# A change to a kernel

A Trainium2 kernel in raw Bass. Each change is traced through the code before it is run; then its result is given, and at the end why.

## The inputs

The reference program's inputs, by name, type and shape:

~~~text
x: float32 [6250, 256]
src: int32 [100000]
dst: int32 [100000]
L0_gnn_W: float32 [8, 256, 32]
L0_gnn_a_src: float32 [8, 32, 1]
L0_gnn_a_dst: float32 [8, 32, 1]
L0_ffn_gate_w: float32 [256, 16]
L0_ffn_gate_b: float32 [16]
L0_ffn_w1: float32 [16, 256, 512]
L0_ffn_b1: float32 [16, 512]
L0_ffn_w2: float32 [16, 512, 256]
L0_ffn_b2: float32 [16, 256]
L0_ffn_gamma: float32 [256]
L0_ffn_beta: float32 [256]
~~~

## The kernel

This version passes the check below. Parts that the changes do not touch are left out, as marked.

~~~python
from contextlib import ExitStack
import concourse.bass as bass
from concourse import mybir
from concourse.alu_op_type import AluOpType as ALU
ACT = mybir.ActivationFunctionType
AXIS_FREE = mybir.AxisListType.X
F32 = mybir.dt.float32
I32 = mybir.dt.int32
U32 = mybir.dt.uint32
P = 128
NODES = 6250
EDGES = 100000
HEADS, F_IN, F_OUT = 8, 256, 32
EXPERTS, HIDDEN, TOP_K = 16, 512, 2
LN_EPS = 1e-5
SUM_EPS = 1e-10
SLOPE = 0.2
FAR_BELOW = -1e30
EXP_TOP = 80.0
TILES = -(-NODES // P)
LAST_ROWS = NODES - (TILES - 1) * P
CHUNKS = -(-EDGES // P)
GROUP = 8
GROUPS = -(-(CHUNKS + TILES - 1) // GROUP)
STEPS = GROUPS * GROUP
STEP_BLOCKS = -(-STEPS // P)
ROW = F_IN + HEADS
AD = HEADS + 1
BATCH = 7
BATCHES = TILES // BATCH
SLOT_TILES = (NODES * TOP_K + EXPERTS * (P - 1)) // P
BLOCKS = EXPERTS * TILES
NO_ROW = 1 << 20
KC = F_IN // P
FC = HIDDEN // P
assert TILES % BATCH == 0 and SLOT_TILES <= P and ROW <= 512
class Marks:
    def __init__(self):
        self.at = {}
    def put(self, name, sem, value):
        assert name not in self.at, name
        self.at[name] = (sem, value)
class Queue:
    def __init__(self, marks, sem):
        self.marks, self.sem, self.count, self.items = marks, sem, 0, []
    def do(self, emit, name=None):
        if name is not None:
            self.count += 1
            self.marks.put(name, self.sem, self.count)
        self.items.append(("do", emit, self.sem if name is not None else None))
    def dma(self, emit, counter, name):
        counter[1] += 16
        if name is not None:
            self.marks.put(name, counter[0], counter[1])
        self.items.append(("dma", emit, counter[0]))
    def wait(self, *names):
        for name in names:
            self.items.append(("wait", name, None))
    def emit(self, eng):
        passed = {}
        for kind, what, sem in self.items:
            if kind == "wait":
                s, value = self.marks.at[what]
                if passed.get(s.name, 0) < value:
                    eng.wait_ge(s, value)
                    passed[s.name] = value
            else:
                ins = what(eng)
                if sem is not None:
                    ins.then_inc(sem, 16 if kind == "dma" else 1)
def build_program(nc, x, src, dst, w_gnn, a_src, a_dst, gate_w, gate_b, w1, b1, w2, b2, gamma, beta, out):
    ctx = ExitStack()
    with ctx:
        ctx.enter_context(nc.allow_non_contiguous_dma(reason="one dst per chunk, few and small"))
        def sb(name, shape, dt=F32):
            return ctx.enter_context(nc.sbuf_tensor(name, shape, dt))
        def dram(name, shape, dt=F32):
            return nc.dram_tensor(name, shape, dt, kind="Internal").ap()
        def sem(name):
            return ctx.enter_context(nc.semaphore(name))
        def counter(name):
            return [sem(name), 0]
        node_rows = dram("node_rows", [TILES * P, ROW])
# ... lines 84 to 87 left out
        src_pad = dram("src_pad", [CHUNKS * P], I32)
        dst_pad = dram("dst_pad", [CHUNKS * P], I32)
# ... lines 90 to 95 left out
        w1_sb = region0[:, :]
        w2_sb = region1[:, :]
        acc = region1[:, 0:TILES * ROW]
        acc_t = acc.rearrange("p (t c) -> p t c", c=ROW)
        over_chunks = region1[:, 0:10 * CHUNKS].rearrange("p (n c) -> p n c", c=CHUNKS)
        first_bc, delta_bc, iota_chunk, junk = [over_chunks[:, n, :] for n in range(4)]
# ... lines 102 to 105 left out
        def next_behind(parts, width):
            nonlocal behind
            behind += width
            return region1[0:parts, behind - width:behind]
        rows_i = next_behind(P, 4 * P).rearrange("p (s m) -> p s m", m=P).bitcast(I32)
        rows_f = next_behind(P, 4 * P).rearrange("p (s m) -> p s m", m=P)
# ... lines 112 to 116 left out
        dloc = region3[:, 0:STEPS]
        src_idx = region3[:, STEPS:2 * STEPS].bitcast(U32)
# ... lines 119 to 122 left out
        cut = [0, TILES * EXPERTS, TILES * 8, TILES * 8, (TILES + 1) * EXPERTS]
# ... lines 124 to 131 left out
        ident = sb("ident", [P, P])
        before = sb("before", [P, P])
        ones = sb("ones", [P, P])
        kcol_i = sb("kcol_i", [P, STEP_BLOCKS], I32)
        kcol = sb("kcol", [P, STEP_BLOCKS])
        step_c = sb("step_c", [P, STEP_BLOCKS])
        step_ci = sb("step_ci", [P, STEP_BLOCKS], U32)
        step_d = sb("step_d", [P, STEP_BLOCKS])
        step_t = sb("step_t", [P, STEP_BLOCKS])
        step_t128 = sb("step_t128", [P, STEP_BLOCKS])
        step_tc = sb("step_tc", [P, STEP_BLOCKS])
        tile_row = sb("tile_row", [1, STEP_BLOCKS * P], I32)
        tfirst = sb("tfirst", [1, GROUPS])
# ... lines 145 to 194 left out
        bank = [ctx.enter_context(nc.psum_tensor(f"bank{i}", [P, 512], F32)) for i in range(8)]
        marks = Marks()
        V = Queue(marks, sem("vector_done"))
        S = Queue(marks, sem("scalar_done"))
        T = Queue(marks, sem("tensor_done"))
        G = Queue(marks, sem("pool_done"))
        D = Queue(marks, sem("sync_done"))
        def copy_s(out_, in_):
            return lambda e: e.activation(out_, in_, ACT.Copy)
        ld = {n: counter(f"ld_{n}") for n in ("dstcopy", "srccopy", "ends", "wg", "gate", "b1")}
# ... lines 205 to 262 left out
        V.do(lambda e: e.tensor_copy(iota_col[:, :], iota_col_i[:, :]))
        V.do(lambda e: e.tensor_copy(kcol[:, :], kcol_i[:, :]))
        V.do(lambda e: e.tensor_copy(iota_chunk, junk.bitcast(I32)), "iota_f")
        V.wait("iota_f")
        V.do(lambda e: e.tensor_scalar(ident[:, :], iota_row[:, :], iota_col[:, :], None, ALU.is_equal))
        V.do(lambda e: e.tensor_scalar(before[:, :], iota_row[:, :], iota_col[:, :], None, ALU.is_gt))
        V.do(lambda e: e.memset(ones[:, :], 1.0), "consts")
        V.do(lambda e: e.tensor_scalar(row_ok[:, :], iota_col[:, :], float(LAST_ROWS), None, ALU.is_lt))
        V.do(lambda e: e.memset(tile_base[:, :, HEADS:AD], 1.0))
        V.do(lambda e: e.memset(neg_max[:, 0:1], -FAR_BELOW))
# ... lines 273 to 280 left out
        V.do(lambda e: e.scalar_tensor_tensor(row_b[:, :], row_b[:, :], 1.0, row_a[:, :], ALU.add,
                                              ALU.subtract), "t2")
        V.wait("t2")
        V.do(lambda e: e.tensor_tensor_scan(row_c[:, :], row_d[:, :], row_b[:, :], 0.0, ALU.mult, ALU.add),
             "t3")
        V.wait("t3")
        V.do(lambda e: e.tensor_tensor(row_c[:, :], row_c[:, :], row_b[:, :], ALU.subtract), "t4")
        V.wait("t4")
        V.do(lambda e: e.tensor_tensor(row_d[:, :], row_a[:, :], row_c[:, :], ALU.subtract), "t5")
        T.wait("consts", "t5")
        for n, row in enumerate((row_c, row_d)):
            for b in range(2):
                lo, hi = b * 512, min(CHUNKS, b * 512 + 512)
                T.do(lambda e, n=n, b=b, row=row, lo=lo, hi=hi: e.matmul(
                    bank[2 * n + b][:, 0:hi - lo], ones[0:1, :], row[:, lo:hi], start=True, stop=True),
                    ("chunk_bc", n, b))
        for n, to in enumerate((first_bc, delta_bc)):
            for b in range(2):
                lo, hi = b * 512, min(CHUNKS, b * 512 + 512)
                S.wait(("chunk_bc", n, b))
                S.do(copy_s(to[:, lo:hi], bank[2 * n + b][:, 0:hi - lo]), ("chunk_sb", n, b))
        V.wait(("chunk_sb", 1, 1))
        for b in range(STEP_BLOCKS):
            V.do(lambda e, b=b: e.tensor_scalar(junk, first_bc, kcol[:, b:b + 1], 0.0, ALU.is_le, ALU.add,
                                                accum_out=step_c[:, b:b + 1]), ("count", b))
            V.wait(("count", b))
        V.do(lambda e: e.tensor_scalar(step_c[:, :], step_c[:, :], -1.0, None, ALU.add), "step_c")
        V.wait("step_c")
        V.do(lambda e: e.tensor_copy(step_ci[:, :], step_c[:, :]), "step_ci")
        for b in range(STEP_BLOCKS):
            V.do(lambda e, b=b: e.scalar_tensor_tensor(junk, iota_chunk, step_c[:, b:b + 1], delta_bc,
                                                       ALU.is_equal, ALU.mult,
                                                       accum_out=step_d[:, b:b + 1]), ("delta", b))
            V.wait(("delta", b))
        V.do(lambda e: e.tensor_tensor(step_t[:, :], step_d[:, :], kcol[:, :], ALU.add), "step_t")
        V.wait("step_t")
        V.do(lambda e: e.tensor_scalar(step_t128[:, :], step_t[:, :], float(P), None, ALU.mult))
        V.do(lambda e: e.tensor_scalar(step_tc[:, :], step_t[:, :], float(TILES - 1), None, ALU.min), "step_tc")
        T.wait("step_tc", ("chunk_sb", 1, 1))
        for n, col in enumerate((step_tc, step_t)):
            for b in range(STEP_BLOCKS):
                T.do(lambda e, n=n, b=b, col=col: e.transpose(
                    bank[2 * n + b // 4][0:1, (b % 4) * P:(b % 4 + 1) * P], col[:, b:b + 1], ident[:, :]),
                    ("tile_tr", n, b))
        V.wait(("tile_tr", 0, STEP_BLOCKS - 1))
        V.do(lambda e: e.tensor_copy(tile_row[:, 0:512], bank[0][0:1, :]))
        V.do(lambda e: e.tensor_copy(tile_row[:, 512:STEP_BLOCKS * P], bank[1][0:1, 0:STEP_BLOCKS * P - 512]),
             "tile_row")
        V.wait(("tile_tr", 1, STEP_BLOCKS - 1))
        half = 512 // GROUP
        V.do(lambda e: e.tensor_copy(tfirst[:, 0:half], bank[2][0:1, 0:512:GROUP]))
        V.do(lambda e: e.tensor_copy(tfirst[:, half:GROUPS], bank[3][0:1, 0:(GROUPS - half) * GROUP:GROUP]),
             "tfirst")
        rows_d = [counter(f"rows_dma{i}") for i in range(4)]
        for b in range(STEP_BLOCKS):
            if b == 0:
                G.wait("step_ci", "src_pad", "dst_pad")
            for n, table in enumerate((src_pad, dst_pad)):
                slot = 2 * (b % 2) + n
                if b >= 2:
                    G.wait(("rows_f", b - 2, n))
                G.dma(lambda e, b=b, slot=slot, table=table: e.indirect_dma_start(
                    rows_i[:, slot, :], None, table.rearrange("(c e) -> c e", e=P),
                    bass.IndirectOffsetOnAxis(step_ci[:, b:b + 1], 0)), rows_d[slot], ("rows", b, n))
        G.wait(("delta", STEP_BLOCKS - 1), "tfirst", ("chunk_bc", 1, 1), "table0")
        G.do(lambda e: e.memset(acc, 0.0), "acc0")
        for b in range(STEP_BLOCKS):
            for n in range(2):
                slot = 2 * (b % 2) + n
                V.wait(("rows", b, n))
                if b >= 2:
                    V.wait(("rows_tr", b - 2, n))
                if n == 0:
                    V.do(lambda e, slot=slot: e.tensor_copy(rows_f[:, slot, :], rows_i[:, slot, :]),
                         ("rows_f", b, n))
                else:
                    V.do(lambda e, slot=slot, b=b: e.tensor_scalar(
                        rows_f[:, slot, :], rows_i[:, slot, :], step_t128[:, b:b + 1], None, ALU.subtract),
                        ("rows_f", b, n))
                T.wait(("rows_f", b, n))
                if b >= 2:
                    T.wait(("rows_sb", b - 2, n))
                elif b == 0:
                    T.wait("tfirst")
                T.do(lambda e, slot=slot: e.transpose(bank[slot][:, 0:P], rows_f[:, slot, :], ident[:, :]),
                     ("rows_tr", b, n))
                w = min(P, STEPS - b * P)
                to = (src_idx, dloc)[n][:, b * P:b * P + w]
                S.wait(("rows_tr", b, n))
                S.do(copy_s(to, bank[slot][:, 0:w]), ("rows_sb", b, n))
        tmp_a = region2[:, 7 * 1024:7 * 1024 + F_IN]
        for c in range(KC):
            for n in range(2):
                V.wait("wg")
                V.do(lambda e, c=c, n=n: e.tensor_tensor(tmp_a, w_cat[:, c, 0:F_IN], a_bc[:, n, :], ALU.mult),
                     ("wa", c, n))
                V.wait(("wa", c, n))
# ... lines 378 to 383 left out
        s_buf = region2[:, 2048:3072].rearrange("p (s f) -> p s f", f=F_IN)
        h_buf = region2[:, 3072:3072 + 8 * ROW].rearrange("p (s c) -> p s c", c=ROW)
        h_out = [counter(f"h_out{i}") for i in range(2)]
        s_out = [counter(f"s_out{i}") for i in range(4)]
        def var_plus_eps(tag, t0, n):
            V.wait((tag, "aggr", t0 + n - 1))
            V.do(lambda e: e.tensor_scalar(var_eps[:, t0:t0 + n], mean_var[:, t0:t0 + n, 1], LN_EPS, None,
                                           ALU.add), (tag, "var_eps", t0))
        def root(tag, t0, n):
            S.wait((tag, "var_eps", t0))
            S.do(lambda e: e.activation(std[:, t0:t0 + n], var_eps[:, t0:t0 + n], ACT.Sqrt), (tag, "std", t0))
        def var_std(tag, t0, n):
            var_plus_eps(tag, t0, n)
            root(tag, t0, n)
        def inv_std(tag, t0, n, rstd=rstd):
            V.wait((tag, "std", t0))
            V.do(lambda e: e.reciprocal(rstd[:, t0:t0 + n], std[:, t0:t0 + n]), (tag, "rstd", t0))
        def rstd_of(tag, t0, n):
            var_std(tag, t0, n)
            inv_std(tag, t0, n)
        def stats_of(tag, t, tile_ap):
            k = t % BATCH
            V.do(lambda e: e.bn_stats(stats[:, k, :], tile_ap), (tag, "stats", t))
            V.wait((tag, "stats", t))
            V.do(lambda e: e.bn_aggr(mean_var[:, t, :], stats[:, k, :]), (tag, "aggr", t))
        def many_stats(tag, t0, tile_ap):
            for t in range(t0, t0 + BATCH + 1):
                if t < t0 + BATCH:
                    V.do(lambda e, t=t: e.bn_stats(stats[:, t % BATCH, :], tile_ap(t)), (tag, "stats", t))
                if t > t0:
                    V.wait((tag, "stats", t - 1))
                    V.do(lambda e, t=t: e.bn_aggr(mean_var[:, t - 1, :], stats[:, (t - 1) % BATCH, :]),
                         (tag, "aggr", t - 1))
        H_GROUP = 4
        def a_stats(q):
            V.wait(("x", q))
            many_stats("A", q * BATCH, lambda t: x_all[:, t, :])
            rstd_of("A", q * BATCH, BATCH)
        a_stats(0)
        T.wait(("w_cat", KC - 1, 1))
        for t in range(TILES):
            q, s4 = t // BATCH, t % 4
            if t % BATCH == 3 and q + 1 < BATCHES:
                a_stats(q + 1)
            if t >= 4:
                V.wait(("A_tr", t - 4), ("A_s", t - 4))
            V.wait(("A", "rstd", q * BATCH))
            V.do(lambda e, t=t, s4=s4: e.tensor_scalar(
                xn_buf[:, s4, :], x_all[:, t, :], mean_var[:, t, 0:1], rstd[:, t:t + 1], ALU.subtract,
                ALU.mult), ("A_xn", t))
            G.wait(("A_xn", t))
            if t >= 4:
                G.wait(("s_out", t - 4))
            G.do(lambda e, t=t, s4=s4: e.tensor_tensor(s_buf[:, s4, :], x_all[:, t, :], xn_buf[:, s4, :],
                                                       ALU.add), ("A_s", t))
            D.wait(("A_s", t))
            D.dma(lambda e, t=t, s4=s4: e.dma_start(x_plus_xn[t * P:(t + 1) * P, :], s_buf[:, s4, :]),
                  s_out[s4], ("s_out", t))
            T.wait(("A_xn", t))
            if t == 0:
                T.wait(("rows_sb", STEP_BLOCKS - 1, 1))
            if t >= 2:
                T.wait(("A_xt", t - 2))
            for c in range(KC):
                T.do(lambda e, t=t, c=c, s4=s4: e.transpose(
                    bank[t % 2][:, c * P:(c + 1) * P], xn_buf[:, s4, c * P:(c + 1) * P], ident[:, :]),
                    ("A_tr", t) if c == KC - 1 else None)
            S.wait(("A_tr", t))
            if t >= 4:
                S.wait(("A_mm", t - 4))
            S.do(copy_s(xt_buf[:, s4, :], bank[t % 2][:, 0:F_IN]), ("A_xt", t))
            def a_matmul(t):
                s4 = t % 4
                T.wait(("A_xt", t))
                if t >= 2:
                    T.wait(("A_h", t - 2), ("A_ad", t - 2))
                for c in range(KC):
                    T.do(lambda e, t=t, c=c, s4=s4: e.matmul(
                        bank[2 + t % 2][:, 0:ROW + HEADS], xt_buf[:, s4, c * P:(c + 1) * P], w_cat[:, c, :],
                        start=(c == 0), stop=(c == KC - 1)), ("A_mm", t) if c == KC - 1 else None)
                s8 = t % 8
                S.wait(("A_mm", t))
                if t >= 8 and t % H_GROUP == 0:
                    S.wait(("h_out", t // H_GROUP - 2))
                S.do(copy_s(h_buf[:, s8, :], bank[2 + t % 2][:, 0:ROW]), ("A_h", t))
                S.do(copy_s(tile_base[:, t, 0:HEADS], bank[2 + t % 2][:, ROW:ROW + HEADS]), ("A_ad", t))
                if t % H_GROUP == H_GROUP - 1 or t == TILES - 1:
                    g = t // H_GROUP
                    n = t % H_GROUP + 1
                    D.wait(("A_h", t))
                    D.dma(lambda e, g=g, n=n: e.dma_start(
                        node_rows[g * H_GROUP * P:(g * H_GROUP + n) * P, :].rearrange("(t p) c -> p t c", p=P),
                        h_buf[:, (g % 2) * H_GROUP:(g % 2) * H_GROUP + n, :]), h_out[g % 2], ("h_out", g))
            if t >= 1:
                a_matmul(t - 1)
        a_matmul(TILES - 1)
        H_OUTS = (TILES - 1) // H_GROUP + 1
        T.wait("b1", ("A_h", TILES - 1), ("A_ad", TILES - 1))
        for f in range(FC):
            T.do(lambda e, f=f: e.transpose(bank[7][:, f * EXPERTS:(f + 1) * EXPERTS],
                                            b1_rows[:, f * P:(f + 1) * P], ident[0:EXPERTS, 0:EXPERTS]),
                 ("b1_tr", f))
        S.wait(("b1_tr", FC - 1))
        S.do(copy_s(b1_col[:, :, :].rearrange("p c e -> p (c e)"), bank[7][:, 0:FC * EXPERTS]), "b1_col")
        w1_ld = counter("ld_w1")
        D.wait(("A_xn", TILES - 1), ("A_s", TILES - 1))
        for e0 in range(0, EXPERTS, 4):
            for c in range(KC):
                D.dma(lambda e, e0=e0, c=c: e.dma_start(
                    w1_sb.rearrange("p (x c f) -> p x c f", c=KC, f=HIDDEN)[:, e0:e0 + 4, c, :],
                    w1[e0:e0 + 4, c * P:(c + 1) * P, :].rearrange("x p f -> p x f")), w1_ld,
                    "w1" if e0 + 4 == EXPERTS and c == KC - 1 else None)
        slot_at = [region2[:, i * GROUP * ROW:(i + 1) * GROUP * ROW] for i in range(3)]
        fourth = TILES * ROW + 8 * P
        slot_at.append(region1[:, fourth:fourth + GROUP * ROW])
        gathered = [v.rearrange("p (j c) -> p j c", c=ROW) for v in slot_at]
        SLOTS = len(gathered)
        row_in = [counter(f"row_in{i}") for i in range(SLOTS)]
        for g in range(GROUPS):
            if g == 0:
                for i in (H_OUTS - 2, H_OUTS - 1):
                    G.wait(("h_out", i))
                G.wait(("rows_sb", STEP_BLOCKS - 1, 0))
                for t in range(TILES - 4, TILES):
                    G.wait(("s_out", t))
# ... lines 509 to 511 left out
            if g >= SLOTS:
                G.wait(("agg", g - SLOTS, GROUP - 1))
            for j in range(GROUP):
                k = g * GROUP + j
                G.dma(lambda e, g=g, j=j, k=k: e.indirect_dma_start(
                    gathered[g % SLOTS][:, j, :], None, node_rows,
                    bass.IndirectOffsetOnAxis(src_idx[:, k:k + 1], 0)), row_in[g % SLOTS],
                    ("row_in", g) if j == GROUP - 1 else None)
        TR_BANKS, Z_BANKS, M_BANK, AGG_BANKS = (0, 1), (2, 3), 4, (5, 6, 7)
        def b_onehot(g, js):
            if g >= GROUPS:
                return
            if g == 0:
                V.wait(("rows_sb", STEP_BLOCKS - 1, 1))
            if g >= 3:
                V.wait(("agg", g - 3, GROUP - 1))
            for j in js:
                k = g * GROUP + j
                V.do(lambda e, g=g, j=j, k=k: e.tensor_scalar(
                    onehot[:, (g % 3) * GROUP + j, :], iota_row[:, :], dloc[:, k:k + 1], None, ALU.is_equal),
                    ("onehot", g, j) if j % 4 == 3 else None)
        def b_transposes(g, halves=(0, 1)):
            for half in halves:
                T.wait(("onehot", g, half * 4 + 3))
                if g >= 1:
                    T.wait(("oh_t", g - 1, half))
                for j in range(half * 4, half * 4 + 4):
                    T.do(lambda e, g=g, j=j, half=half: e.transpose(
                        bank[TR_BANKS[half]][:, (j % 4) * P:(j % 4 + 1) * P],
                        onehot[:, (g % 3) * GROUP + j, :], ident[:, :]),
                        ("oh_tr", g, half) if j % 4 == 3 else None)
                S.wait(("oh_tr", g, half))
                if g >= 1:
                    S.wait(("ad_mm", g - 1))
                S.do(copy_s(onehot_t[:, half * 4:half * 4 + 4, :].rearrange("p s m -> p (s m)"),
                            bank[TR_BANKS[half]][:, :]), ("oh_t", g, half))
        def b_attn_dst(g):
            T.wait(("oh_t", g, 1))
            if g == 0:
                T.wait("tile_row", "inits", ("A_ad", TILES - 1))
            if g >= 2:
                T.wait(("z_add", g - 2), ("cap", g - 2))
            def emit(e, g=g):
                _, tiles = nc.values_load_multi_w_load_instructions(
                    tile_row[0:1, g * GROUP:(g + 1) * GROUP], engines=[mybir.EngineType.PE], min_val=0,
                    max_val=TILES - 1, skip_runtime_bounds_check_because="the value was clamped on chip")
                flat = tile_base[:, :, :].rearrange("p t c -> p (t c)")
                for j in range(GROUP):
                    ins = e.matmul(bank[Z_BANKS[g % 2]][:, j * AD:(j + 1) * AD], onehot_t[:, j, :],
                                   flat[:, bass.ds(tiles[j] * AD, AD)], start=True, stop=True)
                return ins
            T.do(emit, ("ad_mm", g))
            S.wait(("ad_mm", g))
            if g >= 2:
                S.wait(("z_cap", g - 2))
            S.do(lambda e, g=g: e.activation(
                cap[:, g % 2, :],
                bank[Z_BANKS[g % 2]][:, 0:GROUP * AD].rearrange("p (j c) -> p j c", c=AD)[:, :, HEADS],
                ACT.Copy, bias=FAR_BELOW, scale=-2.0 * FAR_BELOW), ("cap", g))
# ... lines 571 to 592 left out
        def b_max_tr(g):
            T.wait(("zmax", g))
            if g >= 1:
                T.wait(("gmax", g - 1))
            T.do(lambda e: e.transpose(bank[M_BANK][0:1, 0:P], zmax[:, g % 2:g % 2 + 1], ident[:, :]),
                 ("max_tr", g))
        def b_max(g):
            V.wait(("max_tr", g))
            V.do(lambda e: e.tensor_reduce(gmax[:, g % 2:g % 2 + 1], bank[M_BANK][0:1, 0:P], AXIS_FREE,
                                           ALU.max), ("gmax", g))
            V.wait(("gmax", g))
            V.do(lambda e: e.tensor_tensor(run_max[:, g + 1:g + 2], run_max[:, g:g + 1],
                                           gmax[:, g % 2:g % 2 + 1], ALU.max), ("run_max", g))
        def b_max_bc(g):
            T.wait(("run_max", g))
            if g >= 1:
                T.wait(("neg_max", g - 1))
            T.do(lambda e: e.matmul(bank[M_BANK][:, P + 8:P + 9], ones[0:1, :], run_max[:, g + 1:g + 2],
                                    start=True, stop=True), ("max_bc", g))
        def b_exp(g):
            S.wait(("max_bc", g))
            S.do(lambda e: e.activation(neg_max[:, g + 1:g + 2], bank[M_BANK][:, P + 8:P + 9], ACT.Copy,
                                        scale=-1.0), ("neg_max", g))
            S.wait(("neg_max", g), ("z_cap", g))
            S.do(lambda e: e.activation(gathered[g % SLOTS][:, :, F_IN:ROW], z[:, g % 2, :, :], ACT.Exp,
                                        bias=neg_max[:, g + 1:g + 2]), ("p", g))
            S.do(lambda e: e.activation(fall[:, g:g + 1], neg_max[:, g:g + 1], ACT.Exp, scale=-1.0,
                                        bias=neg_max[:, g + 1:g + 2]), ("fall", g))
        def b_weigh(g, quarter):
            V.wait(("p", g))
            js = slice(quarter * 2, quarter * 2 + 2)
            hv = gathered[g % SLOTS][:, js, 0:F_IN].rearrange("p j (h o) -> p j h o", o=F_OUT)
            pv = gathered[g % SLOTS][:, js, F_IN:ROW].unsqueeze(3).broadcast_to([P, 2, HEADS, F_OUT])
            V.do(lambda e: e.tensor_tensor(hv, hv, pv, ALU.mult), ("weigh", g, quarter))
        def b_aggregate(g, js):
            for j in js:
                k = g * GROUP + j
                T.wait(("weigh", g, j // 2))
                if k >= 3:
                    T.wait(("add", (k - 3) // GROUP, (k - 3) % GROUP))
                T.do(lambda e, g=g, j=j, k=k: e.matmul(
                    bank[AGG_BANKS[k % 3]][:, 0:ROW], onehot[:, (g % 3) * GROUP + j, :],
                    gathered[g % SLOTS][:, j, :], start=True, stop=True), ("agg", g, j))
        add_tiles = {}
        def b_add_tiles(g):
            def load(e):
                _, add_tiles[g] = nc.values_load_multi_w_load_instructions(
                    tile_row[0:1, g * GROUP:(g + 1) * GROUP], engines=[mybir.EngineType.DVE], min_val=0,
                    max_val=TILES - 1, skip_runtime_bounds_check_because="the value was clamped on chip")
            if g == 0:
                V.wait("acc0", "tile_row")
            V.do(load)
        def b_add(g, j):
            k = g * GROUP + j
            if j == 0:
                V.wait(("fall", g))
            V.wait(("agg", g, j))
            if k >= 1:
                V.wait(("add", (k - 1) // GROUP, (k - 1) % GROUP))
            def emit(e):
                rows = acc[:, bass.ds(add_tiles[g][j] * ROW, ROW)]
                new = bank[AGG_BANKS[k % 3]][:, 0:ROW]
                if j == 0:
                    return e.scalar_tensor_tensor(rows, rows, fall[:, g:g + 1], new, ALU.mult, ALU.add)
                return e.tensor_tensor(rows, rows, new, ALU.add)
            V.do(emit, ("add", g, j))
        b_onehot(0, range(GROUP))
        b_transposes(0)
        b_attn_dst(0)
        for g in range(GROUPS + 1):
            now, last, more = g < GROUPS, g >= 1, g + 1 < GROUPS
            if last:
                b_add_tiles(g - 1)
            if now:
                b_logits(g)
            for j in range(GROUP):
                if last:
                    b_add(g - 1, j)
                if j < 4:
                    b_onehot(g + 1, (4 + j,))
                if now and j == 1:
                    b_max(g)
                if now and j >= 4:
                    b_weigh(g, j - 4)
            if last:
# ... lines 678 to 689 left out
            if more:
                b_transposes(g + 1, (1,))
            if last:
                b_aggregate(g - 1, range(6, GROUP))
            if more:
                b_attn_dst(g + 1)
        LAST = ("add", GROUPS - 1, GROUP - 1)
        T.wait("tfirst", LAST)
        T.do(lambda e: e.matmul(bank[0][:, 0:GROUPS], ones[0:1, :], tfirst[:, :], start=True, stop=True),
             "tfirst_bc")
        V.wait("tfirst_bc", ("neg_max", GROUPS - 1))
        V.do(lambda e: e.tensor_scalar(late[:, :], bank[0][:, 0:GROUPS], iota_col[:, :], -FAR_BELOW,
                                       ALU.is_gt, ALU.mult), "late")
        V.wait("late")
        V.do(lambda e: e.tensor_tensor(late[:, :], late[:, :], neg_max[:, 1:GROUPS + 1], ALU.add), "late2")
        V.wait("late2")
        V.do(lambda e: e.tensor_reduce(late_min[:, :], late[:, :], AXIS_FREE, ALU.min), "late_min")
        V.wait("late_min")
        V.do(lambda e: e.tensor_scalar(late_min[:, :], late_min[:, :], neg_max[:, GROUPS:GROUPS + 1], EXP_TOP,
                                       ALU.subtract, ALU.min), "late3")
        S.wait("late3")
        S.do(lambda e: e.activation(late_min[:, :], late_min[:, :], ACT.Exp), "late4")
        T.wait("late4", "late")
        T.do(lambda e: e.transpose(bank[0][0:1, 0:P], late_min[:, :], ident[:, :]), "eps_tr")
        V.wait("eps_tr")
        V.do(lambda e: e.tensor_scalar(eps_row[:, :], bank[0][0:1, 0:P], SUM_EPS, None, ALU.mult), "eps_row")
        T.wait("eps_row")
        T.do(lambda e: e.matmul(bank[1][:, 0:TILES], ones[0:1, :], eps_row[:, 0:TILES], start=True, stop=True),
             "eps_bc")
        V.wait("eps_bc")
        V.do(lambda e: e.tensor_copy(eps_bc[:, :], bank[1][:, 0:TILES]), "eps")
        V.do(lambda e: e.tensor_scalar(base[:, 0, :], iota_row[:, 0:EXPERTS], float(TILES * P), None, ALU.mult),
             "base0")
        s_all = region2[:, 0:2 * BATCH * F_IN].rearrange("p (s t f) -> p s t f", s=2, f=F_IN)
        y_all = region2[:, 2 * BATCH * F_IN:4 * BATCH * F_IN].rearrange("p (s t f) -> p s t f", s=2, f=F_IN)
        yt_buf = region2[:, 4 * BATCH * F_IN:4 * BATCH * F_IN + 2 * F_IN].rearrange("p (s f) -> p s f", f=F_IN)
        s_in = [counter(f"s_in{i}") for i in range(2)]
        y_out = [counter(f"y_out{i}") for i in range(2)]
        x1_out = [counter(f"x1_out{i}") for i in range(2)]
        table_dma = counter("table_dma")
        w2_ld = counter("ld_w2")
        w2_at = 0
        def rows_of(table, q):
            return table[q * BATCH * P:(q + 1) * BATCH * P, :].rearrange("(t p) f -> p t f", p=P)
        def c_load(q):
            if q < 2:
                D.wait(("agg", GROUPS - 4 + q, GROUP - 1))
            else:
                D.wait(("x1_out", q - 2), ("C_y0", (q - 1) * BATCH - 1))
            D.dma(lambda e: e.dma_start(s_all[:, q % 2, :, :], rows_of(x_plus_xn, q)), s_in[q % 2], ("s_in", q))
# ... lines 740 to 763 left out
        def c_shift(q):
            t0 = q * BATCH
            inv_std("C", t0, BATCH)
            V.wait(("C", "rstd", t0))
            V.do(lambda e: e.scalar_tensor_tensor(shift[:, t0:t0 + BATCH], mean_var[:, t0:t0 + BATCH, 0], -1.0,
                                                  rstd[:, t0:t0 + BATCH], ALU.mult, ALU.mult), ("C_shift", q))
# ... lines 770 to 869 left out
        def c_scatter(q):
            G.wait(("C_pos", q), "table0", "dest")
            for t in range(q * BATCH, (q + 1) * BATCH):
                rows = P if t < TILES - 1 else LAST_ROWS
                for k in range(TOP_K):
                    G.dma(lambda e, t=t, k=k, rows=rows: e.indirect_dma_start(
                        slot_table, bass.IndirectOffsetOnAxis(pos_i[0:rows, k, t:t + 1], 0),
                        dest_i[0:rows, t, k:k + 1], None), table_dma,
                        ("table", t) if k == TOP_K - 1 else None)
        def c_w2(q):
            nonlocal w2_at
            done = BATCH * (q + 1)
            while w2_at < EXPERTS and ((w2_at + 1) * FC * F_IN <= done * ROW or done == TILES):
                x_ = w2_at
                D.dma(lambda e, x_=x_: e.dma_start(
                    w2_sb.rearrange("p (x c f) -> p x c f", c=FC, f=F_IN)[:, x_, :, :],
                    w2[x_, :, :].rearrange("(c p) f -> p c f", p=P)), w2_ld,
                    "w2" if x_ == EXPERTS - 1 else None)
                w2_at += 1
# ... lines 889 to 949 left out
        slots_d = counter("slots_dma")
        G.wait("blk", ("table", TILES - 1))
        G.dma(lambda e: e.indirect_dma_start(slots_i[:, :], None, slot_table.rearrange("(b s) o -> b (s o)", s=P),
                                             bass.IndirectOffsetOnAxis(blk_i[:, :], 0)), slots_d, "slots")
# ... lines 954 to 967 left out
        XG = 4
        at = 0
        def take(n, w):
            nonlocal at
            v = region2[:, at:at + n * w].rearrange("p (s f) -> p s f", f=w)
            at += n * w
            return v
# ... lines 975 to 980 left out
        def d_gather(j):
            if j == 0:
                G.wait("token")
                for q in (BATCHES - 2, BATCHES - 1):
                    G.wait(("y_out", q), ("x1_out", q))
            if j >= XG:
                G.wait(("D_xtr", j - XG))
            G.dma(lambda e: e.indirect_dma_start(xg_buf[:, j % XG, :], None, y0_rows,
                                                 bass.IndirectOffsetOnAxis(token_u[:, j:j + 1], 0)),
                  xg_in[j % XG], ("xg", j))
        def d_scatter(j):
            G.wait(("D_y", j))
            G.dma(lambda e: e.indirect_dma_start(
                choice_rows, bass.IndirectOffsetOnAxis(dest_u[:, j:j + 1], 0), y_buf[:, j % 3, :], None,
                bounds_check=NODES * TOP_K - 1, oob_is_err=False), yb_out[j % 3], ("yb_out", j))
        X_BANKS, HIDT_BANKS, Y_BANKS = (0, 1), (2, 3), (6, 7)
# ... lines 997 to 1011 left out
        def load_experts(queue, use, j):
            if j % GROUP == 0:
                n = min(GROUP, SLOT_TILES - j)
                def load(e):
                    _, experts[use] = nc.values_load_multi_w_load_instructions(
                        expert_row[0:1, j:j + n], engines=[e.engine], min_val=0, max_val=EXPERTS - 1,
                        skip_runtime_bounds_check_because="the value was clamped on chip")
                if j == 0:
                    queue.wait("expert_row")
                queue.do(load)
        def d_weights(j):
            if j == 0:
                V.wait("w1")
            if j >= 2:
                V.wait(("D_l1", j - 2))
            load_experts(V, "weights", j)
            def emit(e):
                x_ = experts["weights"][j % GROUP]
                return e.tensor_copy(w1_buf[:, j % 2, :],
                                     flat_w1[:, bass.ds(x_ * (KC * HIDDEN), KC * HIDDEN)])
            V.do(emit, ("D_w1", j))
# ... lines 1033 to 1049 left out
            def emit_s(e):
                x_ = experts["b1"][j % GROUP]
                flat_b1 = b1_col[:, :, :].rearrange("p c e -> p (c e)")
                for f in range(FC):
                    ins = e.activation(hidt_buf[:, j % 2, f * P:(f + 1) * P],
                                       bank[HIDT_BANKS[j % 2]][:, f * P:(f + 1) * P], ACT.Relu,
                                       bias=flat_b1[:, bass.ds(x_ + f * EXPERTS, 1)])
                return ins
# ... lines 1058 to 1065 left out
            def emit(e):
                x_ = experts["w2"][j % GROUP]
                for f in range(FC):
                    ins = e.matmul(bank[Y_BANKS[j % 2]][:, 0:F_IN], hidt_buf[:, j % 2, f * P:(f + 1) * P],
                                   flat_w2[:, bass.ds(x_ * (FC * F_IN) + f * F_IN, F_IN)],
                                   start=(f == 0), stop=(f == FC - 1))
                return ins
# ... lines 1073 to 1079 left out
            def emit_y(e):
                x_ = experts["b2"][j % GROUP]
                return e.tensor_tensor(y_buf[:, j % 3, :], bank[Y_BANKS[j % 2]][:, 0:F_IN],
                                       b2_bc[:, bass.ds(x_ * F_IN, F_IN)], ALU.add)
# ... lines 1084 to 1101 left out
        E_TILES = (2, 5, 7, 7, 7, 7, 7, 5, 2)
        assert sum(E_TILES) == TILES and max(E_TILES) <= BATCH
        e_first = [sum(E_TILES[:i]) for i in range(len(E_TILES))]
        E_SLOTS = 4
# ... lines 1106 to 1113 left out
        def e_load_x1(i):
            t0, n, s = e_first[i], E_TILES[i], i % E_SLOTS
            if i == 0:
                D.wait(("D_w1", SLOT_TILES - 1))
            if i == 2:
                D.wait(("D_l2", SLOT_TILES - 1))
            if i >= E_SLOTS:
                D.wait(("out", i - E_SLOTS))
            D.dma(lambda e: e.dma_start(e_x1[s][:, 0:n, :], x1_rows[t0 * P:(t0 + n) * P, :].rearrange(
                "(t p) f -> p t f", p=P)), e_x1in[s], ("e_x1", i))
# ... lines 1124 to 1142 left out
        def e_shift(i):
            t0, n = e_first[i], E_TILES[i]
            inv_std("E", t0, n, rstd_y)
            V.wait(("E", "rstd", t0))
            V.do(lambda e: e.scalar_tensor_tensor(
                shift_y[:, t0:t0 + n], mean_var[:, t0:t0 + n, 0], -1.0, rstd_y[:, t0:t0 + n],
                ALU.mult, ALU.mult), ("E_shift", i))
        def e_y0(i):
            t0, n, s = e_first[i], E_TILES[i], i % E_SLOTS
            S.wait(("e_x1", i))
            for k in range(n):
                t = t0 + k
                S.do(lambda e, k=k, t=t: e.activation(e_y[s][:, k, :], e_x1[s][:, k, :], ACT.Identity,
                                                      bias=shift[:, t:t + 1], scale=rstd[:, t:t + 1]),
                     ("E_y0", t))
# ... lines 1158 to 1187 left out
        def on_pe(k):
            return k % 2 == 0
# ... lines 1190 to 1195 left out
            def to_out(k):
                t = t0 + k
                if on_pe(k):
                    S.wait(("E_mm", t))
                    S.do(copy_s(e_x1[s][:, k, :], pe_bank[t][:, 0:F_IN]), ("E_out", t))
# ... lines 1201 to 1241 left out
        LAST_E = len(E_TILES) - 1
# ... lines 1243 to 1268 left out
        def _(eng):
            D.emit(eng)
        @block.scalar
        def _(eng):
            S.emit(eng)
        @block.gpsimd
        def _(eng):
            G.emit(eng)
        @block.tensor
        def _(eng):
            T.emit(eng)
        @block.vector
        def _(eng):
            V.emit(eng)
_INS = ["x", "src", "dst", "L0_gnn_W", "L0_gnn_a_src", "L0_gnn_a_dst", "L0_ffn_gate_w", "L0_ffn_gate_b",
        "L0_ffn_w1", "L0_ffn_b1", "L0_ffn_w2", "L0_ffn_b2", "L0_ffn_gamma", "L0_ffn_beta"]
def kernel(**inputs):
# ... lines 1286 to 1291 left out
    for name in _INS:
        a = _np.ascontiguousarray(inputs[name])
        arrays[f"in_{name}"] = a
        args.append(nc.dram_tensor(f"in_{name}", a.shape, _mybir.dt.from_np(a.dtype), kind="ExternalInput").ap())
    args.append(nc.dram_tensor("out", (NODES, F_IN), _mybir.dt.float32, kind="ExternalOutput").ap())
# ... lines 1297 to 1300 left out
~~~

## The check

Each version is built for the chip and then run in the instruction-level simulator with its race detector on. The run must end, and the outputs must be finite and agree with the reference within bounds. A version can fail by a data race, a semaphore race, a deadlock, NaN or inf, wrong values, a read of memory that it has not written, or a refusal by the build. The simulator fills memory that was never written with NaN and refuses most reads of bytes that still belong to an earlier tile.

## Change 1, to the kernel above

~~~diff
--- before.py
+++ after.py
@@ -292,82 +292,85 @@
             for b in range(2):
                 lo, hi = b * 512, min(CHUNKS, b * 512 + 512)
                 T.do(lambda e, n=n, b=b, row=row, lo=lo, hi=hi: e.matmul(
-                    bank[2 * n + b][:, 0:hi - lo], ones[0:1, :], row[:, lo:hi], start=True, stop=True),
+                    bank[4 + 2 * n + b][:, 0:hi - lo], ones[0:1, :], row[:, lo:hi], start=True, stop=True),
                     ("chunk_bc", n, b))
         for n, to in enumerate((first_bc, delta_bc)):
             for b in range(2):
                 lo, hi = b * 512, min(CHUNKS, b * 512 + 512)
                 S.wait(("chunk_bc", n, b))
-                S.do(copy_s(to[:, lo:hi], bank[2 * n + b][:, 0:hi - lo]), ("chunk_sb", n, b))
-        V.wait(("chunk_sb", 1, 1))
-        for b in range(STEP_BLOCKS):
-            V.do(lambda e, b=b: e.tensor_scalar(junk, first_bc, kcol[:, b:b + 1], 0.0, ALU.is_le, ALU.add,
-                                                accum_out=step_c[:, b:b + 1]), ("count", b))
-            V.wait(("count", b))
-        V.do(lambda e: e.tensor_scalar(step_c[:, :], step_c[:, :], -1.0, None, ALU.add), "step_c")
-        V.wait("step_c")
-        V.do(lambda e: e.tensor_copy(step_ci[:, :], step_c[:, :]), "step_ci")
-        for b in range(STEP_BLOCKS):
-            V.do(lambda e, b=b: e.scalar_tensor_tensor(junk, iota_chunk, step_c[:, b:b + 1], delta_bc,
-                                                       ALU.is_equal, ALU.mult,
-                                                       accum_out=step_d[:, b:b + 1]), ("delta", b))
-            V.wait(("delta", b))
-        V.do(lambda e: e.tensor_tensor(step_t[:, :], step_d[:, :], kcol[:, :], ALU.add), "step_t")
-        V.wait("step_t")
-        V.do(lambda e: e.tensor_scalar(step_t128[:, :], step_t[:, :], float(P), None, ALU.mult))
-        V.do(lambda e: e.tensor_scalar(step_tc[:, :], step_t[:, :], float(TILES - 1), None, ALU.min), "step_tc")
-        T.wait("step_tc", ("chunk_sb", 1, 1))
-        for n, col in enumerate((step_tc, step_t)):
+                S.do(copy_s(to[:, lo:hi], bank[4 + 2 * n + b][:, 0:hi - lo]), ("chunk_sb", n, b))
+        def step_tables():
+            V.wait(("chunk_sb", 1, 1))
             for b in range(STEP_BLOCKS):
-                T.do(lambda e, n=n, b=b, col=col: e.transpose(
-                    bank[2 * n + b // 4][0:1, (b % 4) * P:(b % 4 + 1) * P], col[:, b:b + 1], ident[:, :]),
-                    ("tile_tr", n, b))
-        V.wait(("tile_tr", 0, STEP_BLOCKS - 1))
-        V.do(lambda e: e.tensor_copy(tile_row[:, 0:512], bank[0][0:1, :]))
-        V.do(lambda e: e.tensor_copy(tile_row[:, 512:STEP_BLOCKS * P], bank[1][0:1, 0:STEP_BLOCKS * P - 512]),
-             "tile_row")
-        V.wait(("tile_tr", 1, STEP_BLOCKS - 1))
-        half = 512 // GROUP
-        V.do(lambda e: e.tensor_copy(tfirst[:, 0:half], bank[2][0:1, 0:512:GROUP]))
-        V.do(lambda e: e.tensor_copy(tfirst[:, half:GROUPS], bank[3][0:1, 0:(GROUPS - half) * GROUP:GROUP]),
-             "tfirst")
-        rows_d = [counter(f"rows_dma{i}") for i in range(4)]
-        for b in range(STEP_BLOCKS):
-            if b == 0:
-                G.wait("step_ci", "src_pad", "dst_pad")
-            for n, table in enumerate((src_pad, dst_pad)):
-                slot = 2 * (b % 2) + n
-                if b >= 2:
-                    G.wait(("rows_f", b - 2, n))
-                G.dma(lambda e, b=b, slot=slot, table=table: e.indirect_dma_start(
-                    rows_i[:, slot, :], None, table.rearrange("(c e) -> c e", e=P),
-                    bass.IndirectOffsetOnAxis(step_ci[:, b:b + 1], 0)), rows_d[slot], ("rows", b, n))
-        G.wait(("delta", STEP_BLOCKS - 1), "tfirst", ("chunk_bc", 1, 1), "table0")
-        G.do(lambda e: e.memset(acc, 0.0), "acc0")
-        for b in range(STEP_BLOCKS):
-            for n in range(2):
-                slot = 2 * (b % 2) + n
-                V.wait(("rows", b, n))
-                if b >= 2:
-                    V.wait(("rows_tr", b - 2, n))
-                if n == 0:
-                    V.do(lambda e, slot=slot: e.tensor_copy(rows_f[:, slot, :], rows_i[:, slot, :]),
-                         ("rows_f", b, n))
-                else:
-                    V.do(lambda e, slot=slot, b=b: e.tensor_scalar(
-                        rows_f[:, slot, :], rows_i[:, slot, :], step_t128[:, b:b + 1], None, ALU.subtract),
-                        ("rows_f", b, n))
-                T.wait(("rows_f", b, n))
-                if b >= 2:
-                    T.wait(("rows_sb", b - 2, n))
-                elif b == 0:
-                    T.wait("tfirst")
-                T.do(lambda e, slot=slot: e.transpose(bank[slot][:, 0:P], rows_f[:, slot, :], ident[:, :]),
-                     ("rows_tr", b, n))
-                w = min(P, STEPS - b * P)
-                to = (src_idx, dloc)[n][:, b * P:b * P + w]
-                S.wait(("rows_tr", b, n))
-                S.do(copy_s(to, bank[slot][:, 0:w]), ("rows_sb", b, n))
+                V.do(lambda e, b=b: e.tensor_scalar(junk, first_bc, kcol[:, b:b + 1], 0.0, ALU.is_le, ALU.add,
+                                                    accum_out=step_c[:, b:b + 1]), ("count", b))
+                V.wait(("count", b))
+                yield
+            V.do(lambda e: e.tensor_scalar(step_c[:, :], step_c[:, :], -1.0, None, ALU.add), "step_c")
+            V.wait("step_c")
+            V.do(lambda e: e.tensor_copy(step_ci[:, :], step_c[:, :]), "step_ci")
+            for b in range(STEP_BLOCKS):
+                V.do(lambda e, b=b: e.scalar_tensor_tensor(junk, iota_chunk, step_c[:, b:b + 1], delta_bc,
+                                                           ALU.is_equal, ALU.mult,
+                                                           accum_out=step_d[:, b:b + 1]), ("delta", b))
+                V.wait(("delta", b))
+                yield
+            V.do(lambda e: e.tensor_tensor(step_t[:, :], step_d[:, :], kcol[:, :], ALU.add), "step_t")
+            V.wait("step_t")
+            V.do(lambda e: e.tensor_scalar(step_t128[:, :], step_t[:, :], float(P), None, ALU.mult))
+            V.do(lambda e: e.tensor_scalar(step_tc[:, :], step_t[:, :], float(TILES - 1), None, ALU.min), "step_tc")
+            T.wait("step_tc", ("chunk_sb", 1, 1))
+            for n, col in enumerate((step_tc, step_t)):
+                for b in range(STEP_BLOCKS):
+                    T.do(lambda e, n=n, b=b, col=col: e.transpose(
+                        bank[4 + 2 * n + b // 4][0:1, (b % 4) * P:(b % 4 + 1) * P], col[:, b:b + 1], ident[:, :]),
+                        ("tile_tr", n, b))
+            V.wait(("tile_tr", 0, STEP_BLOCKS - 1))
+            V.do(lambda e: e.tensor_copy(tile_row[:, 0:512], bank[4][0:1, :]))
+            V.do(lambda e: e.tensor_copy(tile_row[:, 512:STEP_BLOCKS * P], bank[5][0:1, 0:STEP_BLOCKS * P - 512]),
+                 "tile_row")
+            V.wait(("tile_tr", 1, STEP_BLOCKS - 1))
+            half = 512 // GROUP
+            V.do(lambda e: e.tensor_copy(tfirst[:, 0:half], bank[6][0:1, 0:512:GROUP]))
+            V.do(lambda e: e.tensor_copy(tfirst[:, half:GROUPS], bank[7][0:1, 0:(GROUPS - half) * GROUP:GROUP]),
+                 "tfirst")
+            yield
+            rows_d = [counter(f"rows_dma{i}") for i in range(4)]
+            for b in range(STEP_BLOCKS):
+                if b == 0:
+                    G.wait("step_ci", "src_pad", "dst_pad")
+                for n, table in enumerate((src_pad, dst_pad)):
+                    slot = 2 * (b % 2) + n
+                    if b >= 2:
+                        G.wait(("rows_f", b - 2, n))
+                    G.dma(lambda e, b=b, slot=slot, table=table: e.indirect_dma_start(
+                        rows_i[:, slot, :], None, table.rearrange("(c e) -> c e", e=P),
+                        bass.IndirectOffsetOnAxis(step_ci[:, b:b + 1], 0)), rows_d[slot], ("rows", b, n))
+            for b in range(STEP_BLOCKS):
+                for n in range(2):
+                    slot = 2 * (b % 2) + n
+                    V.wait(("rows", b, n))
+                    if b >= 2:
+                        V.wait(("rows_tr", b - 2, n))
+                    if n == 0:
+                        V.do(lambda e, slot=slot: e.tensor_copy(rows_f[:, slot, :], rows_i[:, slot, :]),
+                             ("rows_f", b, n))
+                    else:
+                        V.do(lambda e, slot=slot, b=b: e.tensor_scalar(
+                            rows_f[:, slot, :], rows_i[:, slot, :], step_t128[:, b:b + 1], None, ALU.subtract),
+                            ("rows_f", b, n))
+                    T.wait(("rows_f", b, n))
+                    if b >= 2:
+                        T.wait(("rows_sb", b - 2, n))
+                    elif b == 0:
+                        T.wait("tfirst")
+                    T.do(lambda e, slot=slot: e.transpose(bank[4 + slot][:, 0:P], rows_f[:, slot, :], ident[:, :]),
+                         ("rows_tr", b, n))
+                    w = min(P, STEPS - b * P)
+                    to = (src_idx, dloc)[n][:, b * P:b * P + w]
+                    S.wait(("rows_tr", b, n))
+                    S.do(copy_s(to, bank[4 + slot][:, 0:w]), ("rows_sb", b, n))
+                    yield
         tmp_a = region2[:, 7 * 1024:7 * 1024 + F_IN]
         for c in range(KC):
             for n in range(2):
@@ -421,8 +424,18 @@
             rstd_of("A", q * BATCH, BATCH)
         a_stats(0)
         T.wait(("w_cat", KC - 1, 1))
+        tables = step_tables()
+        blanked = 0
         for t in range(TILES):
             q, s4 = t // BATCH, t % 4
+            next(tables, None)
+            if ("tfirst" in marks.at) and t % 3 == 0 and blanked < TILES:
+                n = min(7, TILES - blanked)
+                if blanked == 0:
+                    G.wait(("delta", STEP_BLOCKS - 1), "tfirst", "table0")
+                G.do(lambda e, lo=blanked * ROW, hi=(blanked + n) * ROW: e.memset(acc[:, lo:hi], 0.0),
+                     ("acc0", blanked))
+                blanked += n
             if t % BATCH == 3 and q + 1 < BATCHES:
                 a_stats(q + 1)
             if t >= 4:
@@ -440,8 +453,6 @@
             D.dma(lambda e, t=t, s4=s4: e.dma_start(x_plus_xn[t * P:(t + 1) * P, :], s_buf[:, s4, :]),
                   s_out[s4], ("s_out", t))
             T.wait(("A_xn", t))
-            if t == 0:
-                T.wait(("rows_sb", STEP_BLOCKS - 1, 1))
             if t >= 2:
                 T.wait(("A_xt", t - 2))
             for c in range(KC):
@@ -477,6 +488,8 @@
             if t >= 1:
                 a_matmul(t - 1)
         a_matmul(TILES - 1)
+        assert blanked == TILES and next(tables, "end") == "end"
+        marks.put("acc0", *marks.at[("acc0", TILES - 7)])
         H_OUTS = (TILES - 1) // H_GROUP + 1
         T.wait("b1", ("A_h", TILES - 1), ("A_ad", TILES - 1))
         for f in range(FC):
@@ -485,14 +498,6 @@
                  ("b1_tr", f))
         S.wait(("b1_tr", FC - 1))
         S.do(copy_s(b1_col[:, :, :].rearrange("p c e -> p (c e)"), bank[7][:, 0:FC * EXPERTS]), "b1_col")
-        w1_ld = counter("ld_w1")
-        D.wait(("A_xn", TILES - 1), ("A_s", TILES - 1))
-        for e0 in range(0, EXPERTS, 4):
-            for c in range(KC):
-                D.dma(lambda e, e0=e0, c=c: e.dma_start(
-                    w1_sb.rearrange("p (x c f) -> p x c f", c=KC, f=HIDDEN)[:, e0:e0 + 4, c, :],
-                    w1[e0:e0 + 4, c * P:(c + 1) * P, :].rearrange("x p f -> p x f")), w1_ld,
-                    "w1" if e0 + 4 == EXPERTS and c == KC - 1 else None)
         slot_at = [region2[:, i * GROUP * ROW:(i + 1) * GROUP * ROW] for i in range(3)]
         fourth = TILES * ROW + 8 * P
         slot_at.append(region1[:, fourth:fourth + GROUP * ROW])
@@ -656,6 +661,15 @@
                     return e.scalar_tensor_tensor(rows, rows, fall[:, g:g + 1], new, ALU.mult, ALU.add)
                 return e.tensor_tensor(rows, rows, new, ALU.add)
             V.do(emit, ("add", g, j))
+        w1_ld = counter("ld_w1")
+        def load_w1(part):
+            e0, c = part // KC * 4, part % KC
+            if part == 0:
+                D.wait(("A_xn", TILES - 1), ("A_s", TILES - 1))
+            D.dma(lambda e: e.dma_start(
+                w1_sb.rearrange("p (x c f) -> p x c f", c=KC, f=HIDDEN)[:, e0:e0 + 4, c, :],
+                w1[e0:e0 + 4, c * P:(c + 1) * P, :].rearrange("x p f -> p x f")), w1_ld,
+                "w1" if e0 + 4 == EXPERTS and c == KC - 1 else None)
         b_onehot(0, range(GROUP))
         b_transposes(0)
         b_attn_dst(0)
@@ -693,6 +707,9 @@
                 b_aggregate(g - 1, range(6, GROUP))
             if more:
                 b_attn_dst(g + 1)
+            if g % 8 == 7 and g // 8 < EXPERTS // 4 * KC:
+                D.wait(("agg", g - 1, GROUP - 1))
+                load_w1(g // 8)
         LAST = ("add", GROUPS - 1, GROUP - 1)
         T.wait("tfirst", LAST)
         T.do(lambda e: e.matmul(bank[0][:, 0:GROUPS], ones[0:1, :], tfirst[:, :], start=True, stop=True),
~~~

### Trace

1. Hunks in order.
 - Hunk 1: the `chunk_bc` matmuls and `chunk_sb` copies move from banks 0-3 to banks 4-7. Everything after them goes into a generator `step_tables()` with `yield`s: counts, deltas, `tile_row`, `tfirst`, the 14 indirect gathers on G, and the `rows_f`/`rows_tr`/`rows_sb` chain. `tile_tr` and `rows_tr` also use banks 4-7. The single `acc` memset leaves.
 - Hunk 2: in the A loop, `next(tables, None)` runs once per `t`, and `acc` is cleared in parts named `("acc0", blanked)` on G.
 - Hunk 3: `T.wait(("rows_sb", STEP_BLOCKS - 1, 1))` at `t == 0` is removed.
 - Hunk 4: an assert after the loop, and `marks.put("acc0", ...)`.
 - Hunks 5 to 7: the w1 loads leave the end of phase A; `load_w1(part)` issues them on D every eighth `g`.

2. Constants. TILES = 49. CHUNKS = 782. GROUPS = ceil(830 / 8) = 104, STEPS = 832, STEP_BLOCKS = 7. ROW = 264.

3. Does the generator finish in 49 calls? There are 7 yields after counts (t = 0..6), 7 after deltas (t = 7..13), one after `tfirst` (t = 14), and 14 in the rows loop (t = 15..28). The call at t = 29 exhausts it. The assert's `next(tables, "end") == "end"` holds.

4. Are all parts of `acc` cleared? `"tfirst" in marks.at` is true from t = 14, and `t % 3 == 0` gives t = 15, 18, 21, 24, 27, 30, 33. With n = 7 that is 7 parts and 49 tiles, the last starting at 42 = TILES - 7. `("acc0", 42)` exists, so `"acc0"` names the last memset on G. The first part waits for `("delta", 6)`, `"tfirst"` and `"table0"`. The dropped `("chunk_bc", 1, 1)` is implied: V reaches `tfirst` only after `("tile_tr", 1, 6)`, which T issues after `("chunk_sb", 1, 1)`, which S issues after the chunk matmul. Closed.

5. Banks. Phase A transposes write `bank[t % 2]` and its matmuls write `bank[2 + t % 2]`, so banks 0-3 only. The tables use banks 4-7. `tile_tr` overwrites banks 4-7 after `T.wait("step_tc", ("chunk_sb", 1, 1))`; `("chunk_sb", 1, 1)` is the last of four S copies. `rows_tr` for b = 0 waits for `"tfirst"`, the last V read of those banks; b = 1 follows it on T. For b >= 2, `("rows_sb", b - 2, n)` frees the slot. The removed T wait protected banks 0-3, which the tables no longer touch.

6. Who now waits on what in the A loop? For G, order of items matters, since each queue is emitted as an in-order stream and a `wait_ge` on it holds all that follows. At t = 15 the generator resumes after the `tfirst` yield. The first rows loop has no `yield` in it, so all 14 gathers enter G at once:
 `if b >= 2: G.wait(("rows_f", b - 2, n))` before each one.
 The list on G at t = 15 is therefore: gathers b = 0, 1; wait `rows_f(0,0)`, gather (2,0); wait `rows_f(0,1)`, gather (2,1); and so on to wait `rows_f(4,1)`, gather (6,1). Next come the first `acc` memset and, last, `("A_s", 15)`.

7. Where does V produce those marks? The second rows loop yields after every (b, n). So t = 15 emits `rows_f(0,0)`, t = 16 `rows_f(0,1)`, t = 17 `rows_f(1,0)`, t = 18 `rows_f(1,1)`, t = 19 `rows_f(2,0)`, t = 20 `rows_f(2,1)`, and t = 24 `rows_f(4,1)`.

8. Does V need anything from G in between? In the A loop, after the `next` call:
 `if t >= 4: V.wait(("A_tr", t - 4), ("A_s", t - 4))`
 t = 16, 17, 18 wait for `A_s` 12, 13, 14, which sit on G ahead of the gathers, so they pass. At t = 19, V first emits `rows_f(2,0)` and then waits for `("A_s", 15)`.

9. Can `A_s(15)` be reached by then? G passes waits `rows_f(0,0)` through `rows_f(1,1)` (gathers of b = 2 and 3) and `rows_f(2,0)` (gather (4,0)). Next comes the wait for `rows_f(2,1)` before gather (4,1). That mark is V's count at t = 20, behind V's wait on `A_s(15)` at t = 19. `A_s(15)` is behind G's wait for `rows_f(2,1)`. The cycle is V(t = 19) waits on G `A_s(15)`; G waits on V `rows_f(2,1)`.

10. Could counts satisfy the wait otherwise? `vector_done` rises only through V's own `do` items, one each; V is held, and its value is below the mark of `rows_f(2,1)`. `pool_done` rises only through named G `do` items; the gathers increment their `rows_dma` counters instead. Could `passed` elide either wait? In `emit` a wait is elided only when the same queue has already waited for an equal or higher value of that semaphore. G's latest earlier `vector_done` wait is `rows_f(2,0)`, lower. V's latest `pool_done` wait is `A_s(14)`, lower than `A_s(15)`. Both are emitted. The old order had no such cycle, because V had the whole rows chain before any `A_s` wait.

11. Could something fail sooner? The vector stream between t = 0 and t = 18: `junk`, `first_bc`, `delta_bc` and `iota_chunk` are in region1 at 0..4*782, and `acc` is cleared only after the last delta. `s_buf` and `h_buf` are in region2, and `s_buf` writes begin after `A_xn(0)`, which V issues after `("chunk_sb", 1, 1)`. The places of `row_c`, `row_d`, `xn_buf`, `xt_buf` and `w_cat` are in lines left out. `tmp_a` writes come before that V wait, so if the hidden row buffers overlapped `tmp_a`, T's reads would rest on hidden orders. The printed lines show no such overlap.

12. Index tables: `src_idx` and `dloc` are first read after G's `("rows_sb", 6, 0)` and V's `("rows_sb", 6, 1)` at g = 0; both waits remain. Closed.

13. w1: `g % 8 == 7` with `g // 8 < 8` gives g = 7, 15, ..., 63, eight parts; `e0 = part // 2 * 4`, `c = part % 2` covers all. Part 7 carries the name `"w1"`. Part 0 waits for the last `A_xn` and `A_s`, so `x_all` is free to the extent it was before. D's waits for `("agg", g - 1, 7)` are on T items that do not depend on w1. Closed.

14. Weighing. The cycle of steps 8 to 9 is certain on every schedule, because it rests only on queue order and counts. The hidden overlap in step 11 is only possible. The forecast is that the vector and pool streams stop at t = 19 of phase A, with sync, tensor and scalar starved behind them.

Verdict before the run: it deadlocks (chance of passing: 3 in 100).

### Result

The version deadlocked.

~~~text
DeadlockException: Deadlock detected!
simulate(): machine quiescent with 50 timeline(s) still parked — deadlock:
  core 0 I-107: parked on SemWait { wait: SyncWait { sync_type: semaphore, id: 103, ant_name: Some("pool_done"), wait_mode: sem_ge_imm, wait_value: Some(21), wait_reg: None }, receive_overhead_ns: 0 }
  core 0 I-26595: parked on SemWait { wait: SyncWait { sync_type: semaphore, id: 103, ant_name: Some("pool_done"), wait_mode: sem_ge_imm, wait_value: Some(21), wait_reg: None }, receive_overhead_ns: 7 }
  core 0 I-437: parked on SemWait { wait: SyncWait { sync_type: semaphore, id: 102, ant_name: Some("tensor_done"), wait_mode: sem_ge_imm, wait_value: Some(61), wait_reg: None }, receive_overhead_ns: 8 }
[cut]
~~~

## Trying a fix

Steps 6 to 9 found this cycle. `pool_done` 21 likely is `A_s(15)`: fifteen earlier `A_s`, one `acc0` part and four counts likely from omitted lines. Each gather must enter G only after its `rows_f` has entered V; `tensor_done` 61 then likely is `A_tr(19)`, starved. The message is cut.

~~~diff
--- before.py
+++ after.py
@@ -337,14 +337,15 @@
             yield
             rows_d = [counter(f"rows_dma{i}") for i in range(4)]
-            for b in range(STEP_BLOCKS):
-                if b == 0:
-                    G.wait("step_ci", "src_pad", "dst_pad")
-                for n, table in enumerate((src_pad, dst_pad)):
-                    slot = 2 * (b % 2) + n
-                    if b >= 2:
-                        G.wait(("rows_f", b - 2, n))
-                    G.dma(lambda e, b=b, slot=slot, table=table: e.indirect_dma_start(
-                        rows_i[:, slot, :], None, table.rearrange("(c e) -> c e", e=P),
-                        bass.IndirectOffsetOnAxis(step_ci[:, b:b + 1], 0)), rows_d[slot], ("rows", b, n))
+            def gather_rows(b, n):
+                slot, table = 2 * (b % 2) + n, (src_pad, dst_pad)[n]
+                if b >= 2:
+                    G.wait(("rows_f", b - 2, n))
+                G.dma(lambda e: e.indirect_dma_start(
+                    rows_i[:, slot, :], None, table.rearrange("(c e) -> c e", e=P),
+                    bass.IndirectOffsetOnAxis(step_ci[:, b:b + 1], 0)), rows_d[slot], ("rows", b, n))
+            G.wait("step_ci", "src_pad", "dst_pad")
+            for b in range(2):
+                for n in range(2):
+                    gather_rows(b, n)
             for b in range(STEP_BLOCKS):
                 for n in range(2):
@@ -371,4 +372,6 @@
                     S.wait(("rows_tr", b, n))
                     S.do(copy_s(to, bank[4 + slot][:, 0:w]), ("rows_sb", b, n))
+                    if b + 2 < STEP_BLOCKS:
+                        gather_rows(b + 2, n)
                     yield
         tmp_a = region2[:, 7 * 1024:7 * 1024 + F_IN]
~~~

Four gathers enter G first; each later one follows the `rows_f` that frees its slot, so every printed wait of the chain names an item queued before it, and the cycle is gone. Slots, counters and the 14 yields stay as they were. The remaining risk is a fault the deadlock hid: a buffer in omitted lines that relied on the tables ending before phase A, or the later w1 loads. Passing is likely. Chance of passing: 85 in 100.

The patched version passed the check.

The run confirms that the queue order was the fault, and none that the deadlock hid was reported; the patched version was not run on a chip. The patch cures it and gives up only queueing all 14 gathers together. "Each gather must enter G only after" is false: the first four need no `rows_f`, and gather (4,0) passed although queued early. The counts laid to omitted lines remain guesses.

## Why change 1 failed

`Queue.emit` issues each engine's waits in list order, so a wait queued early on G holds every later G item, `A_s` included. A gather's wait may stand ahead of `A_s(t)` only if its `rows_f` enters V before V waits for that `A_s(t)`.

Before the change V had the whole rows chain ahead of any `A_s` wait, which protected the gather loop. The semaphores could never be satisfied on a chip either, so it would hang (not run).

The trace in hindsight. The forecast was right, and steps 8 and 9 decided it. Step 14 is loose where it says "the vector and pool streams stop at t = 19": V stops there, but G stops at gather (4,1), in items queued at t = 15. In step 10, only the named `do` items of V raise `vector_done`. Step 11 rested on left-out lines for the row buffers. The patched version leaves that `tmp_a` order as it was and passed the simulator, so no overlap was reported there.

To carry over. When a producer loop and its consumer loop are interleaved into another loop, list each queue's items per trip. Check that no wait needs a mark whose item stands behind a wait that itself needs, directly or through other queues, an item behind the first wait on the first wait's own queue.
